# Cross-attention with conditioned layer normalisation, output projection and a residual

A Trainium2 kernel in raw Bass, and a series of changes to it. Each change is traced through the code, then its result is given.

The prologue turns `cond` into modulation rows on the scalar, vector and tensor engines, then normalises blocks of 512 tokens of `x` and `ctx`, transposes and modulates them, projects them, and stores hi and lo splits to DRAM. Buffers such as `xin`, `hn`, `xt`, `hi` and `lo` alternate by block parity, while `stats`, `aggr`, `var_eps`, `rstd` and `xb` exist once. The second part runs attention by head group and query block with a softmax shift taken from sampled maxima, then computes a flag that decides whether an exact second run and its epilogue are executed. Each engine runs its own program, and hand-written semaphore counts order them; several semaphores are first raised to `START` by Pool so that waits for early blocks pass.

## The inputs

The reference program's inputs, by name, type and shape:

~~~text
x: float32 [1, 4096, 512]
ctx_1024: float32 [1, 3202, 512]
cond_1024: float32 [1, 512]
L0_xcond_Wq: float32 [512, 512]
L0_xcond_bq: float32 [512]
L0_xcond_Wkv: float32 [512, 1024]
L0_xcond_bkv: float32 [1024]
L0_xcond_Wp: float32 [512, 512]
L0_xcond_bp: float32 [512]
L0_xcond_Wss_q: float32 [512, 1024]
L0_xcond_bss_q: float32 [1024]
L0_xcond_Wss_kv: float32 [512, 1024]
L0_xcond_bss_kv: float32 [1024]
~~~

## The kernel

This version passes the check below. Parts that the changes do not touch are left out, as marked.

~~~python
from contextlib import ExitStack
import concourse.bass as bass
from concourse import mybir
P = 128
F32 = mybir.dt.float32
F32R = mybir.dt.float32r
I32 = mybir.dt.int32
ALU = mybir.AluOpType
ACT = mybir.ActivationFunctionType
AX_X = mybir.AxisListType.X
RMAX = bass.bass_isa.ReduceOp.max
ds = bass.ds
EPS = 1e-5
NH = 16
SHIFT_OK_SUM = 1e25
SHIFT_OK_RECIP = 1e20
def cross_attention(nc, x, ctx, cond, Wq, bq, Wkv, bkv, Wp, bp, Wss_q, bss_q, Wss_kv, bss_kv, out):
    _, LQ, H = x.shape
    LKV = ctx.shape[1]
    DH = H // NH
    FT = H // P
    HG = P // DH
    NG = NH // HG
    QB = 512
    NB = LQ // QB
    TPB = QB // P
    NT = LKV // P
    TAIL = LKV - NT * P
    CT = 5
    NC = NT // CT
    KB = -(-LKV // QB)
    KP = KB * QB
    RING = 3
    PR = 5
    ADDS = NT - 1
    LAST = NG - 1
    ITEMS = 2 * NT + 1
    UNITS = NG * NB
    SCALE = float(DH) ** -0.5
    SEL = P + TAIL
# ... lines 41 to 43 left out
    q_dram = nc.dram_tensor("q_split", [2, H, LQ], F32).ap()
    k_dram = nc.dram_tensor("k_split", [2, H, KP], F32).ap()
    v_dram = nc.dram_tensor("v_full", [KP, H], F32).ap()
    xt_dram = nc.dram_tensor("ctx_t", [H, KP], F32).ap()
    xb_dram = nc.dram_tensor("x_bias", [LQ, H], F32).ap()
    o_dram = nc.dram_tensor("o_sums", [H, LQ], F32).ap()
    l_dram = nc.dram_tensor("l_sums", [NH, LQ], F32).ap()
    r_dram = nc.dram_tensor("l_recip", [NH, LQ], F32).ap()
    START = 64
# ... lines 53 to 56 left out
    flag = outer.enter_context(nc.sbuf_tensor("flag", [1, 1], I32))
    flag_ready = outer.enter_context(nc.semaphore("flag_ready"))
    def again(eng):
        eng.wait_ge(flag_ready, 1)
        return eng.If(eng.value_load(flag[0:1, 0:1], min_val=0, max_val=1))
    def prologue():
        with ExitStack() as st:
            def sb(name, shape, dt=F32):
                return st.enter_context(nc.sbuf_tensor(name, shape, dt))
            def sem(name):
                return st.enter_context(nc.semaphore(name))
# ... lines 68 to 73 left out
            silu_c = sb("silu_c", [P, FT])
            wss = [sb(f"wss{i}", [P, FT, 2 * H]) for i in range(2)]
            bss = sb("bss", [1, 2, 2 * H])
            ss_row = sb("ss_row", [1, 2, 2 * H])
            mod = sb("mod", [P, 2, 2 * FT])
# ... lines 79 to 94 left out
            var_eps = sb("var_eps", [P, TPB])
            minus_half = sb("minus_half", [P, TPB])
            rstd = sb("rstd", [P, TPB])
            bank = st.enter_context(nc.psum_tensor("bank", [P, 8, 512], F32))
            consts = sem("consts")
            cond_in = sem("cond_in")
            wss_in = [sem(f"wss_in{w}") for w in range(2)]
            bp_in = sem("bp_in")
            weights_in = sem("weights_in")
            silu_step = sem("silu_step")
            ss_done = sem("ss_done")
            ss_rows = sem("ss_rows")
            ss_cols = sem("ss_cols")
# ... lines 108 to 116 left out
            h_ready = sem("h_ready")
            t_ready = sem("t_ready")
            xt_ready = sem("xt_ready")
            proj_done = sem("proj_done")
# ... lines 121 to 125 left out
            v_out = sem("v_out")
            from_start = [stat_step, h_ready, t_ready, xt_ready, proj_done, lo_ready, v_ready, v_out, xb_out]
            from_start += split_out + xt_out
            class Blk:
                def __init__(self, half, off, kv, last=False):
                    self.half, self.off, self.kv, self.last = half, off, kv, last
                    self.n = 2 * half + off
# ... lines 133 to 139 left out
            N_ALL = NB + KB
            def ahead(b, d):
                if isinstance(b.half, int):
                    n = b.n + d
                    return Blk(n // 2, n % 2, n >= NB, n == N_ALL - 1) if n < N_ALL else None
                return Blk(b.half, b.off + d, b.kv)
            def blocks(eng):
                with eng.Fori(0, NB // 2 - 1) as i:
                    yield Blk(i, 0, False)
                    yield Blk(i, 1, False)
                yield Blk(NB // 2 - 1, 0, False)
                yield Blk(NB // 2 - 1, 1, False)
                with eng.Fori(NB // 2, (N_ALL - 3) // 2) as i:
                    yield Blk(i, 0, True)
                    yield Blk(i, 1, True)
                for n in range(N_ALL - 3, N_ALL):
                    yield Blk(n // 2, n % 2, True, n == N_ALL - 1)
            with nc.Block() as block:
                @block.sync
                def _(sp):
                    def first_load(b):
                        sp.dma_start(xin[b][:, :, :], x2[b * QB:(b + 1) * QB, :].rearrange("(j p) f -> p j f", p=P)
                                     ).then_inc(first_in[b], 16)
                    sp.dma_start(cond_c[:, :], cond[0].rearrange("(t p) -> p t", p=P),
                                 allow_slow_non_contiguous=True).then_inc(cond_in, 16)
                    for w, (weight, bias) in enumerate(((Wss_q, bss_q), (Wss_kv, bss_kv))):
                        sp.dma_start(wss[w][:, :, :], weight.rearrange("(t p) n -> p t n", p=P)).then_inc(wss_in[w], 16)
                        sp.dma_start(bss[:, w, :], bias.rearrange("(a n) -> a n", a=1)).then_inc(wss_in[w], 16)
                        if w == 0:
                            sp.dma_start(bp_b[:, :], bp.rearrange("(a n) -> a n", a=1)
                                         .broadcast_to([P, H])).then_inc(bp_in, 16)
                        first_load(w)
                    for b in blocks(sp):
                        cols = ds(b.token0(), QB)
                        if b.kv:
                            sp.wait_ge(xt_ready, START + FT * (b.n + 1))
                            sp.dma_start(xt_dram[:, cols].rearrange("(t p) q -> p t q", p=P),
                                         xt[b.par][:, :, :]).then_inc(xt_out[b.par], 16)
                        dst = (k_dram if b.kv else q_dram)[:, 0:b.m_tiles * P, :]
                        sp.wait_ge(lo_ready, START + b.splits + b.m_tiles)
                        sp.sem_inc(sp_carrier, 1)
                        for part, tile in ((0, hi), (1, lo)):
                            sp.dma_start(dst[part, :, cols].rearrange("(t p) q -> p t q", p=P),
                                         tile[b.par][:, 0:b.m_tiles, :].bitcast(F32)).then_inc(split_out[b.par], 16)
                        if b.kv:
                            sp.wait_ge(v_ready, START + b.n - NB + 1)
                            sp.dma_start(v_dram[cols, 0:P].rearrange("(j p) f -> p j f", p=P),
                                         vs[:, :, :]).then_inc(v_out, 16)
                    for par in range(2):
                        sp.wait_ge(split_out[par], START + 32 * ((N_ALL + 1 - par) // 2))
                        sp.wait_ge(xt_out[par], START + 16 * ((KB + 1 - par) // 2))
                    sp.wait_ge(v_out, START + 16 * KB)
                    sp.wait_ge(xb_out, START + 16 * NB)
                @block.gpsimd
                def _(pool):
                    raise_to_start(pool, from_start)
                    nc.gpsimd.memset(ident[:, :], 0.0).then_inc(consts, 1)
                    nc.gpsimd.memset(one1[:, :], 1.0).then_inc(consts, 1)
                    nc.gpsimd.memset(minus_half[:, :], -0.5).then_inc(consts, 1)
                    pool.wait_ge(consts, 3)
                    nc.gpsimd.affine_select(out=ident[:, :], in_=ident[:, :], compare_op=ALU.not_equal, fill=1.0,
                                            base=0, pattern=[[-1, P]], channel_multiplier=1).then_inc(consts, 1)
                    def inverse_deviation(b):
                        pool.wait_ge(stat_step, START + 3 * (b.n + 1))
                        nc.gpsimd.tensor_tensor(rstd[:, :], var_eps[:, :], minus_half[:, :],
                                                ALU.pow).then_inc(rstd_ready, 1)
                    def load(b):
                        pool.wait_ge(h_ready, START + b.n - 1)
                        src = ctx2 if b.kv else x2
                        full = 1 if b.last else TPB
                        pool.dma_start(xin[b.par][:, 0:full, :],
                                     src[ds(b.token0(), P * full), :].rearrange("(j p) f -> p j f", p=P)
                                     ).then_inc(x_in[b.par], 16)
                        if b.last:
                            pool.dma_start(xin[b.par][0:TAIL, full, :], ctx2[NT * P:LKV, :]).then_inc(x_in[b.par], 16)
                    inverse_deviation(Blk(0, 0, False))
                    for first, end, kv in ((1, NB // 2, False), (NB // 2, N_ALL // 2, True)):
                        with pool.Fori(first, end) as half:
                            load(Blk(half, 0, kv))
                            inverse_deviation(Blk(half - 1, 1, kv))
                            load(Blk(half, 1, kv))
                            inverse_deviation(Blk(half, 0, kv))
                    load(Blk(N_ALL // 2, 0, True, True))
                    inverse_deviation(Blk(N_ALL // 2 - 1, 1, True))
                    inverse_deviation(Blk(N_ALL // 2, 0, True, True))
                @block.tensor
                def _(pe):
                    pe.wait_ge(silu_step, 4)
                    for w in range(2):
                        pe.wait_ge(wss_in[w], 32)
                        for half in range(2):
                            for k in range(FT):
                                mm = nc.tensor.matmul(bank[0:1, 2 * w + half, :], silu_c[:, k:k + 1],
                                                      wss[w][:, k, half * H:(half + 1) * H],
                                                      start=(k == 0), stop=(k == FT - 1))
                        mm.then_inc(ss_done, 1)
                    pe.wait_ge(consts, 4)
                    for w in range(2):
                        pe.wait_ge(ss_rows, w + 1)
# ... lines 239 to 243 left out
                    def transposes(b):
                        pe.wait_ge(h_ready, START + b.n + 1)
                        for f in range(FT):
                            pe.wait_ge(xt_ready, START + FT * (b.n - 1) + f + 1)
                            for j in range(TPB):
                                mm = nc.tensor.transpose(bank[:, f, j * P:(j + 1) * P],
                                                         hn[b.par][:, j, f * P:(f + 1) * P], ident[:, :])
                            mm.then_inc(t_ready, 1)
                    transposes(Blk(0, 0, False))
                    pe.wait_ge(weights_in, 16 * (5 + TPB))
                    for b in blocks(pe):
# ... lines 255 to 275 left out
                                                          start=(k == 0), stop=(k == FT - 1))
                            mm.then_inc(proj_done, 1)
                @block.scalar
                def _(act):
                    act.wait_ge(cond_in, 16)
                    nc.scalar.activation(silu_e[:, :], cond_c[:, :], ACT.Exp, scale=-1.0).then_inc(silu_step, 1)
                    act.wait_ge(wss_in[0], 32)
                    act.dma_start(wq[:, :, :], Wq.rearrange("(t p) n -> p t n", p=P)).then_inc(weights_in, 16)
                    act.dma_start(bq_c[:, :], bq.rearrange("(t p) -> p t", p=P),
                                  allow_slow_non_contiguous=True).then_inc(weights_in, 16)
                    for w, col in ((wk0, 0), (wv0, H)):
                        act.dma_start(w[:, :, :],
                                      Wkv[:, col:col + P].rearrange("(t p) n -> p t n", p=P)).then_inc(weights_in, 16)
                    act.dma_start(bk_c[:, :], bkv[0:H].rearrange("(t p) -> p t", p=P),
                                  allow_slow_non_contiguous=True).then_inc(weights_in, 16)
                    for j in range(TPB):
                        act.dma_start(bv0_b[:, j, :], bkv[H:H + P].rearrange("(a n) -> a n", a=1)
                                      .broadcast_to([P, P])).then_inc(weights_in, 16)
                    def modulate(b):
                        first_kv = isinstance(b.n, int) and b.n == NB
                        act.wait_ge(proj_done, START + b.results - (2 if b.kv and not first_kv else FT))
                        if b.kv:
                            act.wait_ge(xt_out[b.par], START + 16 * (b.use - NB // 2))
                        w = 1 if b.kv else 0
                        for f in range(FT):
                            act.wait_ge(t_ready, START + FT * b.n + f + 1)
                            nc.scalar.activation(xt[b.par][:, f, :], bank[:, f, :], ACT.Identity,
                                                 scale=mod[:, w, f:f + 1],
                                                 bias=mod[:, w, FT + f:FT + f + 1]).then_inc(xt_ready, 1)
                    def store_residual(b):
                        act.wait_ge(xb_ready, b.n + 1)
                        act.dma_start(xb_dram[ds(b.token0(), QB), :].rearrange("(j p) f -> p j f", p=P),
                                     xb[:, :, :]).then_inc(xb_out, 16)
                    store_residual(Blk(0, 0, False))
                    act.wait_ge(mod_ready, 1)
                    act.wait_ge(weights_in, 16 * (5 + TPB))
                    modulate(Blk(0, 0, False))
                    for b in blocks(act):
                        if ahead(b, 1):
                            modulate(ahead(b, 1))
                            if not ahead(b, 1).kv:
                                store_residual(ahead(b, 1))
                        bias = bk_c if b.kv else bq_c
                        act.wait_ge(split_out[b.par], START + 32 * b.use)
                        for m in range(b.m_tiles):
                            act.wait_ge(proj_done, START + b.results + m + 1)
                            src = bank[:, 4 + (2 * b.par if b.kv else m), :]
                            nc.scalar.activation(hi[b.par][:, m, :], src, ACT.Identity,
                                                 bias=bias[:, m:m + 1]).then_inc(hi_ready, 1)
                @block.vector
                def _(dve):
                    dve.wait_ge(silu_step, 1)
                    nc.vector.tensor_scalar_add(silu_d[:, :], silu_e[:, :], 1.0).then_inc(silu_step, 1)
                    dve.wait_ge(silu_step, 2)
                    nc.vector.reciprocal(silu_r[:, :], silu_d[:, :]).then_inc(silu_step, 1)
                    dve.wait_ge(silu_step, 3)
                    nc.vector.tensor_tensor(silu_c[:, :], silu_r[:, :], cond_c[:, :], ALU.mult).then_inc(silu_step, 1)
                    def normalise(b):
                        tiles = range(TPB)
                        if isinstance(b.n, int) and b.n < 2:
                            dve.wait_ge(first_in[b.n], 16)
                        else:
                            dve.wait_ge(x_in[b.par], 16 * b.use + (16 if b.last else 0))
                        dve.wait_ge(t_ready, START + FT * (b.n - 1))
                        for j in tiles:
                            i = nc.vector.bn_stats(stats[:, j, :], xin[b.par][:, j, :])
                        i.then_inc(stat_step, 1)
                        dve.wait_ge(stat_step, START + 3 * b.n + 1)
                        dve.sem_inc(wait_carrier, 1)
                        for j in tiles:
                            i = nc.vector.bn_aggr(aggr[:, j, :], stats[:, j, :])
                        i.then_inc(stat_step, 1)
                        dve.wait_ge(stat_step, START + 3 * b.n + 2)
                        nc.vector.tensor_scalar_add(var_eps[:, :], aggr[:, :, 1], EPS).then_inc(stat_step, 1)
                        if not b.kv:
                            dve.wait_ge(xb_out, START + 16 * b.n)
                            for j in tiles:
                                i = nc.vector.tensor_tensor(xb[:, j, :], xin[b.par][:, j, :], bp_b[:, :], ALU.add)
                            i.then_inc(xb_ready, 1)
                        dve.wait_ge(rstd_ready, b.n + 1)
                        for j in tiles:
                            i = nc.vector.tensor_scalar(hn[b.par][:, j, :], xin[b.par][:, j, :], aggr[:, j, 0:1],
                                                        rstd[:, j:j + 1], ALU.subtract, ALU.mult)
                        i.then_inc(h_ready, 1)
                    dve.wait_ge(bp_in, 16)
                    normalise(Blk(0, 0, False))
                    for w in range(2):
                        dve.wait_ge(ss_done, w + 1)
                        dve.wait_ge(wss_in[w], 32)
                        nc.vector.tensor_tensor(ss_row[0:1, w, :],
                                                bank[0:1, 2 * w:2 * w + 2, :].rearrange("p a n -> p (a n)"),
                                                bss[0:1, w, :], ALU.add).then_inc(ss_rows, 1)
                    normalise(Blk(0, 1, False))
                    dve.wait_ge(weights_in, 16 * (5 + TPB))
                    dve.wait_ge(ss_cols, 1)
                    cols = bank[:, 4, 0:4 * FT].rearrange("p (w c) -> p w c", w=2)
                    nc.vector.tensor_scalar_add(mod[:, :, 0:FT], cols[:, :, 0:FT], 1.0)
                    nc.vector.tensor_copy(mod[:, :, FT:2 * FT], cols[:, :, FT:2 * FT]).then_inc(mod_ready, 1)
                    for b in blocks(dve):
                        if ahead(b, 2):
                            normalise(ahead(b, 2))
                        bias = bk_c if b.kv else bq_c
                        for m in range(b.m_tiles):
                            dve.wait_ge(hi_ready, b.splits + m + 1)
                            src = bank[:, 4 + (2 * b.par if b.kv else m), :]
                            nc.vector.scalar_tensor_tensor(out=lo[b.par][:, m, :], in0=src, scalar=bias[:, m:m + 1],
                                                           in1=hi[b.par][:, m, :].bitcast(F32),
                                                           op0=ALU.add, op1=ALU.subtract).then_inc(lo_ready, 1)
# ... lines 384 to 389 left out
    def attention_and_check():
        with ExitStack() as st:
            def sb(name, shape, dt=F32):
                return st.enter_context(nc.sbuf_tensor(name, shape, dt))
            def sem(name):
                return st.enter_context(nc.semaphore(name))
# ... lines 396 to 426 left out
            def quarter(i):
                return work[:, i * W5:(i + 1) * W5].rearrange("p (g q) -> p g q", g=NG)
# ... lines 429 to 437 left out
            ring = st.enter_context(nc.psum_tensor("ring", [P, 2 * RING, 512], F32))
            o_ps = st.enter_context(nc.psum_tensor("o_ps", [P, 512], F32))
            l_ps = st.enter_context(nc.psum_tensor("l_ps", [P, 512], F32))
# ... lines 441 to 493 left out
            AT_L = 4
            AT_K = 7
            V_STEPS = (18, 18, 18, 19, 19, 19, 20, 20, 21, 21, 22, 22, 23, 23, 24, 24)
            AT_Y = (0, 9, 14, 19)
            AT_SAMPLE = 18
# ... lines 499 to 509 left out
            def scores_done(U, n):
                return U.u * ITEMS + n + 1
# ... lines 512 to 515 left out
            def load_q(sp, g, U):
                sp.wait_ge(o_ready, START + U.u - 1)
                for r in range(4):
                    src = q_dram[r % 2, ds(g * P, P), ds(U.b * QB, QB)].rearrange("(h d) q -> d h q", d=DH)
                    sp.dma_start(qs[U.par][r * DH:(r + 1) * DH, :, :].bitcast(F32), src).then_inc(q_in[U.par], 16)
# ... lines 521 to 553 left out
            TASK_W = 16 * (3 + TPB)
# ... lines 555 to 558 left out
            def load_xt(sp, T):
                sp.wait_ge(kv_ready, START + 2 * T.t)
                sp.sem_inc(sp_carrier, 1)
                sp.dma_start(xt, xt_dram[:, ds(T.b * QB, QB)].rearrange("(t p) q -> p t q", p=P)).then_inc(xt_in, 16)
            def store_k(sp, T):
                cols = ds(T.b * QB, QB)
                rows = ds((T.g + 1) * P, P)
                sp.wait_ge(lo_done, START + T.t + 1)
                sp.dma_start(k_dram[0, rows, cols], k_hi).then_inc(k_out, 16)
                sp.dma_start(k_dram[1, rows, cols], k_lo).then_inc(k_out, 16)
            def store_v(sp, T):
                cols = ds(T.b * QB, QB)
                rows = ds((T.g + 1) * P, P)
                sp.wait_ge(v_done, START + T.t + 1)
                sp.dma_start(v_dram[cols, rows].rearrange("(j p) f -> p j f", p=P), v_st).then_inc(v_out, 16)
            def load_xy(sp, b, half):
                sp.wait_ge(y_out[half], START + 16 * b)
# ... lines 576 to 582 left out
            def invert(sp, b, groups):
                cols, heads = ds(b * QB, QB), groups * HG
                rows = heads * P // NH
                sp.wait_ge(l_out, START + 16 * (LAST * NB + b + (1 if groups == NG else 0)))
                sp.dma_start(l_blk[0:rows, :], l_dram[0:heads, cols].rearrange("h (a q) -> h a q", a=P // NH)
                             ).then_inc(l_blk_in, 16)
                sp.wait_ge(r_blk_done, b + 1)
                sp.dma_start(r_dram[0:heads, cols].rearrange("h (a q) -> h a q", a=P // NH), r_blk[0:rows, :]
                             ).then_inc(r_blk_out, 16)
            def fetch(sp, b, groups):
# ... lines 593 to 602 left out
            def transfers(sp):
                load_q(sp, 0, Unit(0, 0, 0))
                load_keys(sp, 0, 0, [0])
                for g in groups(sp):
                    load_task_weights(sp, g)
                    load_xt(sp, Task(g, 0))
                    if isinstance(g, int):
                        load_keys(sp, 0, 0, range(1, NC))
                    load_tail(sp, g, g)
                    load_q(sp, g, Unit(g, 0, 1))
                    if not isinstance(g, int):
                        store_o(sp, g - 1, Unit(g - 1, NB // 2 - 1, 1))
                        store_l(sp, g - 1, Unit(g - 1, NB // 2 - 1, 1))
                    store_k(sp, Task(g, 0))
                    def unit(U, prev, nxt):
# ... lines 618 to 633 left out
                U = [Unit(LAST, b // 2, b % 2) for b in range(NB)]
# ... lines 635 to 672 left out
            def exact_transfers(sp):
                with sp.Fori(0, NG) as g:
                    G = g + NG
# ... lines 676 to 690 left out
            def load_sums(queue, runs):
                queue.wait_ge(l_out, START + 16 * runs * UNITS)
                queue.dma_start(l_all, l_dram.rearrange("h (a q) -> (h a) q", a=P // NH)).then_inc(l_in, 16)
# ... lines 694 to 696 left out
                sp.wait_ge(r_out, 16)
            def sample_maxima(pool):
                with pool.Fori(0, NG) as G:
                    pool.wait_ge(sample_max, G + 1)
                    pool.sem_inc(wait_carrier, 1)
                    nc.gpsimd.partition_all_reduce(g_max[:, :], s_max[:, :], P, RMAX).then_inc(group_max, 1)
            def pe_run(pe, first_G, exact):
                def scores(U, n, first):
                    bank = 2 * (n % RING)
                    if n >= RING:
                        pe.wait_ge(e_done, scores_done(U, n - RING))
                    elif not first:
                        pe.wait_ge(e_done, U.u * ITEMS + n - RING + 1)
# ... lines 710 to 713 left out
                    if n == ITEMS - 1:
                        if U.starts_group and not exact:
                            pe.wait_ge(tail_in, 128 * (U.G + 1))
                        for h in range(HG):
                            mm = nc.tensor.matmul(ring[:, bank, :], tail_of(kt, h), qs[U.par][:, h, :],
                                                  start=(h == 0), stop=(h == HG - 1 and not exact))
                        if exact:
                            for h in range(HG):
                                mm = nc.tensor.matmul(ring[:, bank, :], tail_of(row_tail, h), m_row[0:1, h, :],
                                                      start=False, stop=(h == HG - 1))
                    else:
                        t, pair = divmod(n, 2)
                        if U.starts_group and not exact and pair == 0 and t % CT == 0 and t > 0:
                            pe.wait_ge(k_in[t // CT], 80 * (U.G + 1))
                        for i in range(2):
# ... lines 729 to 839 left out
                if exact:
                    with pe.Fori(0, NG) as g:
                        with pe.Fori(0, NB // 2) as half:
                            for par in range(2):
                                U = Unit(g + NG, half, par)
# ... lines 845 to 853 left out
                for g in groups(pe):
# ... lines 855 to 874 left out
                    with pe.Fori(1, NB // 2) as half:
                        U = [Unit(g, half - 1, 0), Unit(g, half - 1, 1), Unit(g, half, 0), Unit(g, half, 1)]
# ... lines 877 to 879 left out
                U = [Unit(LAST - 1, NB // 2 - 1, 1)] + [Unit(LAST, b // 2, b % 2) for b in range(NB)]
                for b in range(NB):
                    def side(t):
# ... lines 883 to 887 left out
                        if 0 <= t - AT_L - 1 < 2:
                            denominators(U[b], [t - AT_L - 1])
                        for j, at in enumerate(AT_Y):
                            if b >= 2 and at <= t < at + NG:
                                if t == at:
# ... lines 893 to 899 left out
                            denominators(U[NB])
                        i = TPB * (b - NB + 2) + j
                        if i >= 2 * RING:
                            pe.wait_ge(y_added, START + TPB * (NB - 2) + i - 2 * RING + 1)
                        for g in range(NG):
                            output_step(b, j, g, ring[:, i % (2 * RING), :])
            def act_run(act, first_G, exact):
                bias = zero_bias if exact else shift
                def take_o(U):
                    act.wait_ge(o_ready, START + U.u + 1)
                    act.wait_ge(o_out, START + 16 * U.u)
                    nc.scalar.activation(o_sb[:, :], o_ps[:, :], ACT.Copy).then_inc(o_taken, 1)
                def take_l(U):
                    act.wait_ge(l_ready, START + U.u + 1)
                    act.wait_ge(l_out, START + 16 * U.u)
                    nc.scalar.activation(l_sb[:, :], l_ps[:, :], ACT.Copy).then_inc(l_taken, 1)
                def unit(U, side):
                    for t in range(NT):
# ... lines 918 to 922 left out
                        for pair in range(2):
# ... lines 924 to 926 left out
                            nc.scalar.activation(pt[t % PR][:, 2 * pair:2 * pair + 2, :], ring[:, bank:bank + 2, :],
                                                 ACT.Exp, scale=SCALE, bias=bias[:, :]).then_inc(e_done, 1)
                        side(t)
                    act.wait_ge(s_ready, scores_done(U, ITEMS - 1))
                    rows = TAIL * HG
                    nc.scalar.activation(pt_tail[U.par][:, :], ring[0:rows, 2 * ((ITEMS - 1) % RING), :],
                                         ACT.Exp, scale=SCALE, bias=bias[0:rows, :]).then_inc(e_done, 1)
                def new_shift(G):
                    if not (isinstance(G, int) and G == 0):
                        act.wait_ge(e_done, G * NB * ITEMS)
                    act.wait_ge(group_max, START + G + 1)
                    nc.scalar.activation(shift[:, :], g_max[:, :], ACT.Copy, scale=-SCALE).then_inc(shift_ready, 1)
                    act.wait_ge(shift_ready, G + 1)
                def split_hi(T):
                    act.wait_ge(kv_ready, START + 2 * T.t + 1)
                    act.wait_ge(k_out, START + 32 * T.t)
                    nc.scalar.activation(k_hi.bitcast(F32R), l_ps[:, :], ACT.Identity, bias=bk_c).then_inc(hi_done, 1)
                if exact:
                    with act.Fori(0, NG) as g:
                        with act.Fori(0, NB // 2) as half:
                            for par in range(2):
                                U = Unit(g + NG, half, par)
# ... lines 949 to 962 left out
                for g in groups(act):
                    before = None if isinstance(g, int) else Unit(g - 1, NB // 2 - 1, 1)
                    unit(Unit(g, 0, 0), side_of(before, Task(g, 0)))
                    with act.Fori(1, NB // 2) as half:
                        U = [Unit(g, half - 1, 0), Unit(g, half - 1, 1), Unit(g, half, 0)]
# ... lines 968 to 971 left out
                U = [Unit(LAST - 1, NB // 2 - 1, 1)] + [Unit(LAST, b // 2, b % 2) for b in range(NB)]
                for b in range(NB):
                    unit(U[b + 1], side_of(U[b], None, AT_L + 4))
                take_o(U[NB])
                take_l(U[NB])
                load_sums(act, 1)
            def dve_run(dve, first_G, exact):
                def unit(U, side):
                    sums = (acc[U.par], acc2)
                    for t in [1] + list(range(3, NT)):
                        k = add_of(t)
                        dve.wait_ge(e_done, scores_done(U, 2 * t + 1))
                        if k == 1:
# ... lines 985 to 1042 left out
                if exact:
                    with dve.Fori(0, NG) as g:
                        with dve.Fori(0, NB // 2) as half:
                            for par in range(2):
                                U = Unit(g + NG, half, par)
# ... lines 1048 to 1051 left out
                for g in groups(dve):
# ... lines 1053 to 1062 left out
                    with dve.Fori(1, NB // 2) as half:
                        U = [Unit(g, half - 1, 0), Unit(g, half - 1, 1), Unit(g, half, 0)]
# ... lines 1065 to 1088 left out
            def reciprocals(dve, runs):
                dve.wait_ge(l_in, 16 * runs)
                nc.vector.reciprocal(r_all, l_all).then_inc(r_ready, 1)
# ... lines 1092 to 1101 left out
            def decide(dve):
                dve.wait_ge(flag_sum, 1)
                nc.vector.tensor_scalar(flag[:, :], l_ps[0:1, 0:1], P - 0.5, None, ALU.is_lt).then_inc(flag_ready, 1)
            with nc.Block() as block:
                @block.sync
                def _(sp):
                    sp.wait_ge(consts, 3)
                    transfers(sp)
                    with again(sp):
                        exact_transfers(sp)
                        sp.wait_ge(o_out, START + 16 * 2 * UNITS)
                        load_sums(sp, 2)
                        store_reciprocals(sp)
                @block.gpsimd
                def _(pool):
                    raise_to_start(pool, from_start)
                    nc.gpsimd.memset(kt[:, :].bitcast(F32), 0.0).then_inc(consts, 1)
                    nc.gpsimd.memset(vt[:, :], 0.0).then_inc(consts, 1)
                    nc.gpsimd.memset(ones_blk[:, :], 1.0).then_inc(consts, 1)
                    blk = ones_blk[:, :].rearrange("p (h d) -> p h d", h=HG)
                    pool.wait_ge(consts, 3)
                    nc.gpsimd.affine_select(out=blk, in_=blk, compare_op=ALU.is_ge, fill=0.0, base=0,
                                            pattern=[[-TAIL, HG], [0, DH]], channel_multiplier=1).then_inc(consts, 1)
                    pool.wait_ge(consts, 4)
                    nc.gpsimd.affine_select(out=blk, in_=blk, compare_op=ALU.is_ge, fill=0.0, base=TAIL - 1,
                                            pattern=[[TAIL, HG], [0, DH]], channel_multiplier=-1).then_inc(consts, 1)
                    sample_maxima(pool)
                    with again(pool):
                        nc.gpsimd.memset(row1, 1.0).then_inc(exact_consts, 1)
                        nc.gpsimd.memset(row_tail, 0.0).then_inc(exact_consts, 1)
                        nc.gpsimd.memset(ident, 0.0).then_inc(exact_consts, 1)
                        pool.wait_ge(exact_consts, 3)
                        for h in range(HG):
                            nc.gpsimd.memset(row_tail[:, h * SEL:h * SEL + TAIL], 1.0).then_inc(exact_consts, 1)
                        nc.gpsimd.affine_select(out=ident, in_=ident, compare_op=ALU.not_equal, fill=1.0,
                                                base=0, pattern=[[-1, P]], channel_multiplier=1
                                                ).then_inc(exact_consts, 1)
                @block.tensor
                def _(pe):
                    pe.wait_ge(consts, 5)
                    pe.wait_ge(fills, 2)
                    pe_run(pe, 0, False)
                    pe.wait_ge(l_step, 4)
                    pe.wait_ge(l_taken, START + UNITS)
                    nc.tensor.matmul(l_ps[0:1, 0:1], l_ok[:, 2:3], ones[:, 0:1], start=True, stop=True
                                     ).then_inc(flag_sum, 1)
                    with again(pe):
                        pe_run(pe, NG, True)
                @block.scalar
                def _(act):
                    act.wait_ge(fills, 2)
                    act_run(act, 0, False)
                    with again(act):
                        act_run(act, NG, True)
                @block.vector
                def _(dve):
                    nc.vector.memset(ones[:, :], 1.0).then_inc(fills, 1)
                    nc.vector.memset(zero_bias[:, :], 0.0).then_inc(fills, 1)
                    dve_run(dve, 0, False)
                    decide(dve)
                    with again(dve):
                        dve_run(dve, NG, True)
                        reciprocals(dve, 2)
    def exact_epilogue():
        with ExitStack() as st:
            def sb(name, shape, dt=F32):
                return st.enter_context(nc.sbuf_tensor(name, shape, dt))
            def sem(name):
                return st.enter_context(nc.semaphore(name))
# ... lines 1171 to 1176 left out
            bank = st.enter_context(nc.psum_tensor("bank_e", [P, 8, 512], F32))
# ... lines 1178 to 1185 left out
            def blocks(eng):
                with eng.Fori(0, NB // 2) as i:
                    yield i, 0, 2 * i
                    yield i, 1, 2 * i + 1
            with nc.Block() as block:
                @block.gpsimd
                def _(pool):
                    raise_to_start(pool, from_start)
                @block.sync
                def _(sp):
                    with again(sp):
                        sp.dma_start(wp[:, :, :], Wp.rearrange("(g p) n -> p g n", p=P)).then_inc(w_in, 16)
                        for i, par, b in blocks(sp):
                            cols = ds(b * QB, QB)
                            sp.wait_ge(on_ready, START + b - 1)
                            sp.dma_start(o_in[par][:, :, :],
                                         o_dram[:, cols].rearrange("(g p) q -> p g q", p=P)).then_inc(in_all[par], 16)
                            for j in range(HG):
                                src = r_dram[:, cols].rearrange("(g j) q -> j g q", j=HG)[j:j + 1, :, :]
                                sp.dma_start(r_b[par][j * DH:(j + 1) * DH, :, :],
                                             src.broadcast_to([DH, NG, QB])).then_inc(in_all[par], 16)
                            sp.wait_ge(y_ready, START + TPB * (b - 1))
                            sp.dma_start(xb[par][:, :, :],
                                         xb_dram[cols, :].rearrange("(j p) f -> p j f", p=P)).then_inc(xb_in[par], 16)
                @block.scalar
                def _(act):
                    with again(act):
                        for i, par, b in blocks(act):
                            act.wait_ge(y_ready, START + TPB * (b + 1))
                            act.dma_start(out2[ds(b * QB, QB), :].rearrange("(j p) f -> p j f", p=P),
                                          y[par][:, :, :]).then_inc(y_out[par], 16)
                        for par in range(2):
                            act.wait_ge(y_out[par], START + 16 * NB // 2)
                @block.tensor
                def _(pe):
                    with again(pe):
                        pe.wait_ge(w_in, 16)
                        for i, par, b in blocks(pe):
                            pe.wait_ge(on_ready, START + b + 1)
                            for j in range(TPB):
                                bk = TPB * par + j
                                pe.wait_ge(y_ready, START + TPB * (b - 2) + j + 1)
                                for g in range(NG):
                                    mm = nc.tensor.matmul(bank[:, bk, :], on[par][:, g, j * P:(j + 1) * P],
                                                          wp[:, g, :], start=(g == 0), stop=(g == NG - 1))
                                mm.then_inc(y_done, 1)
                @block.vector
                def _(dve):
                    def divide(i, par, b):
                        dve.wait_ge(in_all[par], 16 * (1 + HG) * (i + 1))
                        dve.wait_ge(y_done, START + TPB * (b - 1))
                        nc.vector.tensor_tensor(on[par][:, :, :], o_in[par][:, :, :], r_b[par][:, :, :],
                                                ALU.mult).then_inc(on_ready, 1)
                    def add_residual(i, par, b):
                        dve.wait_ge(xb_in[par], 16 * (i + 1))
                        dve.wait_ge(y_out[par], START + 16 * i)
                        for j in range(TPB):
                            dve.wait_ge(y_done, START + TPB * b + j + 1)
                            nc.vector.tensor_tensor(y[par][:, j, :], bank[:, TPB * par + j, :], xb[par][:, j, :],
                                                    ALU.add).then_inc(y_ready, 1)
                    with again(dve):
                        divide(0, 0, 0)
                        with dve.Fori(0, NB // 2 - 1) as i:
                            divide(i, 1, 2 * i + 1)
                            add_residual(i, 0, 2 * i)
                            divide(i + 1, 0, 2 * i + 2)
                            add_residual(i, 1, 2 * i + 1)
                        divide(NB // 2 - 1, 1, NB - 1)
                        add_residual(NB // 2 - 1, 0, NB - 2)
                        add_residual(NB // 2 - 1, 1, NB - 1)
# ... lines 1256 to 1259 left out
_INS = ['x', 'ctx_1024', 'cond_1024', 'L0_xcond_Wq', 'L0_xcond_bq', 'L0_xcond_Wkv', 'L0_xcond_bkv', 'L0_xcond_Wp',
        'L0_xcond_bp', 'L0_xcond_Wss_q', 'L0_xcond_bss_q', 'L0_xcond_Wss_kv', 'L0_xcond_bss_kv']
def kernel(**inputs):
# ... lines 1263 to 1268 left out
    for name in _INS:
        a = _np.ascontiguousarray(inputs[name])
        arrays[f"in_{name}_dram"] = a
        args.append(nc.dram_tensor(f"in_{name}_dram", a.shape, _mybir.dt.from_np(a.dtype), kind="ExternalInput").ap())
    shape = tuple(inputs['x'].shape)
    args.append(nc.dram_tensor("out_dram", shape, _mybir.dt.float32, kind="ExternalOutput").ap())
# ... lines 1275 to 1278 left out
~~~

## The check

Each version is built for the chip and then run in the instruction-level simulator with its race detector on. The run must end, and the outputs must be finite and agree with the reference within bounds. A version can fail by a data race (a PSUM bank conflict among them), a semaphore race, a deadlock, NaN or inf, wrong values, a read of memory that it has not written, or a refusal by the build. The simulator fills memory that was never written with NaN and refuses most reads of bytes that still belong to an earlier tile.

## Change 1, to the kernel above

~~~diff
--- before.py
+++ after.py
@@ -98,7 +98,8 @@
             bank = st.enter_context(nc.psum_tensor("bank", [P, 8, 512], F32))
             consts = sem("consts")
             cond_in = sem("cond_in")
-            wss_in = [sem(f"wss_in{w}") for w in range(2)]
+            wss_part_in = [[sem(f"wss_in{w}{half}") for half in range(2)] for w in range(2)]
+            bss_in = sem("bss_in")
             bp_in = sem("bp_in")
             weights_in = sem("weights_in")
             silu_step = sem("silu_step")
@@ -162,9 +163,12 @@
                                      ).then_inc(first_in[b], 16)
                     sp.dma_start(cond_c[:, :], cond[0].rearrange("(t p) -> p t", p=P),
                                  allow_slow_non_contiguous=True).then_inc(cond_in, 16)
-                    for w, (weight, bias) in enumerate(((Wss_q, bss_q), (Wss_kv, bss_kv))):
-                        sp.dma_start(wss[w][:, :, :], weight.rearrange("(t p) n -> p t n", p=P)).then_inc(wss_in[w], 16)
-                        sp.dma_start(bss[:, w, :], bias.rearrange("(a n) -> a n", a=1)).then_inc(wss_in[w], 16)
+                    for w, bias in enumerate((bss_q, bss_kv)):
+                        sp.dma_start(bss[:, w, :], bias.rearrange("(a n) -> a n", a=1)).then_inc(bss_in, 16)
+                    for w, weight in enumerate((Wss_q, Wss_kv)):
+                        for k in range(0, FT, 2):
+                            rows = weight[k * P:(k + 2) * P, :].rearrange("(t p) n -> p t n", p=P)
+                            sp.dma_start(wss[w][:, k:k + 2, :], rows).then_inc(wss_part_in[w][k // 2], 16)
                         if w == 0:
                             sp.dma_start(bp_b[:, :], bp.rearrange("(a n) -> a n", a=1)
                                          .broadcast_to([P, H])).then_inc(bp_in, 16)
@@ -226,9 +230,10 @@
                 def _(pe):
                     pe.wait_ge(silu_step, 4)
                     for w in range(2):
-                        pe.wait_ge(wss_in[w], 32)
-                        for half in range(2):
-                            for k in range(FT):
+                        for k in range(FT):
+                            if k % 2 == 0:
+                                pe.wait_ge(wss_part_in[w][k // 2], 16)
+                            for half in range(2):
                                 mm = nc.tensor.matmul(bank[0:1, 2 * w + half, :], silu_c[:, k:k + 1],
                                                       wss[w][:, k, half * H:(half + 1) * H],
                                                       start=(k == 0), stop=(k == FT - 1))
@@ -279,7 +284,7 @@
                 def _(act):
                     act.wait_ge(cond_in, 16)
                     nc.scalar.activation(silu_e[:, :], cond_c[:, :], ACT.Exp, scale=-1.0).then_inc(silu_step, 1)
-                    act.wait_ge(wss_in[0], 32)
+                    act.wait_ge(wss_part_in[0][1], 16)
                     act.dma_start(wq[:, :, :], Wq.rearrange("(t p) n -> p t n", p=P)).then_inc(weights_in, 16)
                     act.dma_start(bq_c[:, :], bq.rearrange("(t p) -> p t", p=P),
                                   allow_slow_non_contiguous=True).then_inc(weights_in, 16)
@@ -330,13 +335,12 @@
                     nc.vector.reciprocal(silu_r[:, :], silu_d[:, :]).then_inc(silu_step, 1)
                     dve.wait_ge(silu_step, 3)
                     nc.vector.tensor_tensor(silu_c[:, :], silu_r[:, :], cond_c[:, :], ALU.mult).then_inc(silu_step, 1)
-                    def normalise(b):
-                        tiles = range(TPB)
+                    tiles = range(TPB)
+                    def statistics(b):
                         if isinstance(b.n, int) and b.n < 2:
                             dve.wait_ge(first_in[b.n], 16)
                         else:
                             dve.wait_ge(x_in[b.par], 16 * b.use + (16 if b.last else 0))
-                        dve.wait_ge(t_ready, START + FT * (b.n - 1))
                         for j in tiles:
                             i = nc.vector.bn_stats(stats[:, j, :], xin[b.par][:, j, :])
                         i.then_inc(stat_step, 1)
@@ -347,25 +351,32 @@
                         i.then_inc(stat_step, 1)
                         dve.wait_ge(stat_step, START + 3 * b.n + 2)
                         nc.vector.tensor_scalar_add(var_eps[:, :], aggr[:, :, 1], EPS).then_inc(stat_step, 1)
+                    def scale(b):
                         if not b.kv:
                             dve.wait_ge(xb_out, START + 16 * b.n)
                             for j in tiles:
                                 i = nc.vector.tensor_tensor(xb[:, j, :], xin[b.par][:, j, :], bp_b[:, :], ALU.add)
                             i.then_inc(xb_ready, 1)
+                        dve.wait_ge(t_ready, START + FT * (b.n - 1))
                         dve.wait_ge(rstd_ready, b.n + 1)
                         for j in tiles:
                             i = nc.vector.tensor_scalar(hn[b.par][:, j, :], xin[b.par][:, j, :], aggr[:, j, 0:1],
                                                         rstd[:, j:j + 1], ALU.subtract, ALU.mult)
                         i.then_inc(h_ready, 1)
+                    def normalise(b):
+                        statistics(b)
+                        scale(b)
                     dve.wait_ge(bp_in, 16)
                     normalise(Blk(0, 0, False))
                     for w in range(2):
+                        if w == 1:
+                            statistics(Blk(0, 1, False))
                         dve.wait_ge(ss_done, w + 1)
-                        dve.wait_ge(wss_in[w], 32)
+                        dve.wait_ge(bss_in, 32)
                         nc.vector.tensor_tensor(ss_row[0:1, w, :],
                                                 bank[0:1, 2 * w:2 * w + 2, :].rearrange("p a n -> p (a n)"),
                                                 bss[0:1, w, :], ALU.add).then_inc(ss_rows, 1)
-                    normalise(Blk(0, 1, False))
+                    scale(Blk(0, 1, False))
                     dve.wait_ge(weights_in, 16 * (5 + TPB))
                     dve.wait_ge(ss_cols, 1)
                     cols = bank[:, 4, 0:4 * FT].rearrange("p (w c) -> p w c", w=2)
~~~

The change splits each wss load into two pieces with own semaphores, gives the bss rows a shared bss_in, reorders the modulation matmuls, and splits normalise into statistics and scale, running Blk(0, 1)'s statistics earlier. Two things are to be checked: whether statistics, now ahead of the t_ready wait, overwrites only buffers whose readers have finished, and whether interleaved halves accumulate independently in bank, each piece arriving first.

`statistics` writes `stats`, `aggr` and `var_eps`; `hn` is written only in `scale`, still behind `dve.wait_ge(t_ready, START + FT * (b.n - 1))`. `stats` and `aggr` are read on the vector engine alone, `scale` of block n - 1 always precedes `statistics` of block n, and the vector engine's own waits on `stat_step` cover those reads before each overwrite. The outside reader of `var_eps` is Pool's `ALU.pow`. `scale` of block n - 1 waits for `rstd_ready` n, so that read is over before `statistics` of block n, `statistics(Blk(0, 1, False))` included. That call needs `first_in[1]`, which the sync engine issues behind no wait. Each overwritten buffer is free.

Each index of `bank` is 512 fp32, one 2 KiB bank, and the halves use indices 2w and 2w + 1. The Trainium skill, page "PSUM — Partial Sum Buffer", confines the clearing by a group's first matmul to one bank, so neither half disturbs the other. With FT = 4, the waits at k = 0 and k = 2 each ask 16 of a semaphore raised by one load. Matmuls complete in program order, so `ss_done` on the eighth covers both halves. `bss_in` at 32 is the sum of two loads.

Verdict: it passes the check.

Result: the version passed the check.

## Change 2, on top of change 1

~~~diff
--- before.py
+++ after.py
@@ -357,7 +357,6 @@
                             for j in tiles:
                                 i = nc.vector.tensor_tensor(xb[:, j, :], xin[b.par][:, j, :], bp_b[:, :], ALU.add)
                             i.then_inc(xb_ready, 1)
-                        dve.wait_ge(t_ready, START + FT * (b.n - 1))
                         dve.wait_ge(rstd_ready, b.n + 1)
                         for j in tiles:
                             i = nc.vector.tensor_scalar(hn[b.par][:, j, :], xin[b.par][:, j, :], aggr[:, j, 0:1],
~~~

The change removes the wait on t_ready from scale, which stood just before the writes to hn[b.par]. Two things are to be checked: whether the remaining xb_out and rstd_ready waits order the first reuse of hn[b.par] after the transposes of block b.n - 2, and whether for kv blocks, which skip xb_out, the preceding iteration's hi_ready waits order that reuse likewise.

`hn[b.par]` of block n was last read by the transposes of block n - 2, which bring `t_ready` to `START + FT * (n - 1)`. Blocks 0 and 1 are first writes. For a q block n >= 2, `xb_out` at `START + 16 * n` takes all of stores 0 to n - 1, because store n waits for an `xb_ready` that this same `scale` raises later. Store n - 1 follows `modulate` of block n - 1 in the scalar program. For n = 2, that `modulate` passed `t_ready` at START + 8, and START + 4 is needed. `rstd_ready` adds nothing, since Pool waits before it on `stat_step` and `h_ready`, which the vector engine raises. The q reuse is ordered by `xb_out`.

For a kv block n, `normalise(ahead(b, 2))` runs after the iteration of block n - 3 has passed its `hi_ready` waits. The scalar engine, a strict FIFO, writes that `hi` after `modulate(ahead(b, 1))` of block n - 2, whose last wait is `START + FT * b.n + f + 1` with f = 3. That equals `START + FT * (n - 1)`, the count of the removed wait, so the kv reuse is ordered too.

Verdict: it passes the check.

Result: the version passed the check.

## Change 3, on top of change 1

~~~diff
--- before.py
+++ after.py
@@ -163,12 +163,11 @@
                                      ).then_inc(first_in[b], 16)
                     sp.dma_start(cond_c[:, :], cond[0].rearrange("(t p) -> p t", p=P),
                                  allow_slow_non_contiguous=True).then_inc(cond_in, 16)
-                    for w, bias in enumerate((bss_q, bss_kv)):
-                        sp.dma_start(bss[:, w, :], bias.rearrange("(a n) -> a n", a=1)).then_inc(bss_in, 16)
-                    for w, weight in enumerate((Wss_q, Wss_kv)):
+                    for w, (weight, bias) in enumerate(((Wss_q, bss_q), (Wss_kv, bss_kv))):
                         for k in range(0, FT, 2):
                             rows = weight[k * P:(k + 2) * P, :].rearrange("(t p) n -> p t n", p=P)
                             sp.dma_start(wss[w][:, k:k + 2, :], rows).then_inc(wss_part_in[w][k // 2], 16)
+                        sp.dma_start(bss[:, w, :], bias.rearrange("(a n) -> a n", a=1)).then_inc(bss_in, 16)
                         if w == 0:
                             sp.dma_start(bp_b[:, :], bp.rearrange("(a n) -> a n", a=1)
                                          .broadcast_to([P, H])).then_inc(bp_in, 16)
~~~

The change issues each bss row's load after the two wss pieces of the same w instead of ahead of all weights, and keeps the vector engine's wait of 32 on bss_in. Two things are to be checked: whether the sync engine reaches the second bss load without needing anything the vector engine does after that wait, and whether 32 on bss_in means both rows have landed.

The sync program issues `cond_c`, two pieces of `wss[0]`, `bss[:, 0, :]`, `bp_b`, `first_load(0)`, two pieces of `wss[1]`, `bss[:, 1, :]` and `first_load(1)`. Its first `sp.wait_ge` stands behind all of them, in the loop over `blocks(sp)`. The vector engine meets `dve.wait_ge(bss_in, 32)` after `normalise(Blk(0, 0, False))` and `ss_done` 1. Those rest on `bp_in`, `first_in[0]`, Pool's `rstd_ready` and the matmuls of w = 0, none of which reads `ss_row`. The second load is thus issued whatever the vector engine does, and no circle closes.

Two trips raise `bss_in` by 16 each, so its total is 32 and one load contributes at most 16. The count reaches 32 only when both transfers have delivered their full increments, whichever finishes first. `bias` comes from the same pair as `weight`, so `bss_q` goes to row 0 and `bss_kv` to row 1, which are disjoint. Both passes wait for 32, and each read of `bss[0:1, w, :]` follows both rows.

Verdict: it passes the check.

Result: the version passed the check.

## Change 4, on top of change 3

~~~diff
--- before.py
+++ after.py
@@ -371,7 +371,7 @@
                         if w == 1:
                             statistics(Blk(0, 1, False))
                         dve.wait_ge(ss_done, w + 1)
-                        dve.wait_ge(bss_in, 32)
+                        dve.wait_ge(bss_in, 16 * (w + 1))
                         nc.vector.tensor_tensor(ss_row[0:1, w, :],
                                                 bank[0:1, 2 * w:2 * w + 2, :].rearrange("p a n -> p (a n)"),
                                                 bss[0:1, w, :], ALU.add).then_inc(ss_rows, 1)
~~~

The change lowers the vector engine's wait on bss_in from 32 in both passes to 16 * (w + 1). Two things are to be checked: whether a count of 16 on bss_in, which both row loads increment, can be reached only when all of bss[0:1, 0, :] has landed, and whether the count of 32 in the second pass covers bss[0:1, 1, :].

The sync engine issues `bss[:, 0, :]` and later `bss[:, 1, :]`, each with `.then_inc(bss_in, 16)`, and no `sp.wait_ge` separates them. Both can have raised `bss_in` when the vector engine stands at its first pass, which now asks for 16. The Trainium skill, page "DMA: Bandwidth & Descriptors", says that completion is not FIFO per issuing engine and that the early increments of a later transfer can fill the count of an earlier one. The `ss_done` wait in front covers only the matmuls on `wss[0]`, whose pieces are separate transfers, so it says nothing about row 0 of `bss`. A count of 16 can therefore be met by the load of row 1.

In the second pass the count is 32. Two loads of 16 make exactly that sum, so it covers `bss[0:1, 1, :]`, and the fault is confined to w = 0. There the wait on `bss_in` does not identify which load satisfied it.

Verdict: it fails with a semaphore race.

Result: the version failed with a semaphore race.

~~~text
SemaphoreRace: DVE (I-1216) waits for semaphore $107 bss_in >= 16, which can be met by SP (I-55) (incremented it to 16) and also by SP (I-60) (incremented it to 32): on hardware the wait may pass after either.
~~~

## Change 5, on top of change 1

~~~diff
--- before.py
+++ after.py
@@ -169,6 +169,7 @@
                         for k in range(0, FT, 2):
                             rows = weight[k * P:(k + 2) * P, :].rearrange("(t p) n -> p t n", p=P)
                             sp.dma_start(wss[w][:, k:k + 2, :], rows).then_inc(wss_part_in[w][k // 2], 16)
+                        sp.dma_start(bss[:, w, :], bias.rearrange("(a n) -> a n", a=1)).then_inc(bss_in, 16)
                         if w == 0:
                             sp.dma_start(bp_b[:, :], bp.rearrange("(a n) -> a n", a=1)
                                          .broadcast_to([P, H])).then_inc(bp_in, 16)
@@ -372,7 +373,7 @@
                         if w == 1:
                             statistics(Blk(0, 1, False))
                         dve.wait_ge(ss_done, w + 1)
-                        dve.wait_ge(bss_in, 32)
+                        dve.wait_ge(bss_in, 16 * (w + 1))
                         nc.vector.tensor_tensor(ss_row[0:1, w, :],
                                                 bank[0:1, 2 * w:2 * w + 2, :].rearrange("p a n -> p (a n)"),
                                                 bss[0:1, w, :], ALU.add).then_inc(ss_rows, 1)
~~~

The change adds a load into bss[:, w, :] after the wss pieces of each w, keeping the earlier pair of bss loads, and waits for 16 * (w + 1) on bss_in instead of 32. Two things are to be checked: whether bias names the vector belonging to row w when the added load is issued, and whether the bss_in count guarantees every write to that row has landed before its read.

`for w, bias in enumerate((bss_q, bss_kv))` has ended when the weight loop starts, and that loop binds only `w` and `weight`. `bias` still names `bss_kv`. On its first trip the added line therefore loads `bss_kv` into `bss[:, 0, :]`, the row that the earlier pair filled from `bss_q`. The row's contents are a second fault.

Between the first load of row 0 and this one the sync engine issues row 1 and two pieces of `wss[0]`, with no wait on `bss_in`. The Trainium skill, page "DMA: Bandwidth & Descriptors", states that two DMAs through the same engine and queue are not ordered in their writes, and that placing both on one queue is not a substitute for a wait on the first one's semaphore. Two writes of the same 1024 elements are thus in flight unordered, on a chip as well.

Four loads now raise `bss_in` to 64 in total, while the reads wait for 16 and 32, so neither count shows that every write to its row has landed. The sync engine reaches the second write of row 0 without any wait, whereas the reads stand behind `ss_done`, so the conflict between the two writes of `bss` is met first.

Verdict: it fails with a data race.

Result: the version failed with a data race.

~~~text
RaceCondition: Single-core race (core 0)
WRITE(bss) without proper synchronization with prior op WRITE(bss) that updates bss_in to 16, but this WRITE only waited on bss_in >= 0. Both are SDMA packets (numbered per (queue, engine) ring, over the whole run, in the order their producers registered them): prior is packets on HWDGE queue of SP (qSPDynamicHW) engines 0 (#1 on engine 0); current is packets on HWDGE queue of SP (qSPDynamicHW) engines 0 (#5 on engine 0): same ring (engine 0), but no packet from #1 up to (not including) #5 carries DMB or WB, and a bit on the later packet itself orders nothing before it. Remedy: DMB or WB on th [cut]
[cut]
~~~
